# A change to a kernel

A Trainium2 kernel in raw Bass. Each change is traced through the code before it is run; then its result is given, and at the end why.

## The inputs

From the reference program:

~~~python
kernel_name = 'mk_sandwich_d1_jaxref_r8_db61d0'
~~~

The reference program's inputs, by name, type and shape:

~~~text
L0_attn_x: float32 [16, 256, 128]
L0_attn_ln1_g: float32 [2, 128]
L0_attn_ln1_b: float32 [2, 128]
L0_attn_wq: float32 [2, 128, 128]
L0_attn_bq: float32 [2, 128]
L0_attn_wk: float32 [2, 128, 128]
L0_attn_bk: float32 [2, 128]
L0_attn_wv: float32 [2, 128, 128]
L0_attn_bv: float32 [2, 128]
L0_attn_wo: float32 [2, 128, 128]
L0_attn_bo: float32 [2, 128]
L0_attn_ln2_g: float32 [2, 128]
L0_attn_ln2_b: float32 [2, 128]
L0_attn_w1: float32 [2, 128, 512]
L0_attn_b1: float32 [2, 512]
L0_attn_w2: float32 [2, 512, 128]
L0_attn_b2: float32 [2, 128]
L0_attn_lnf_g: float32 [128]
L0_attn_lnf_b: float32 [128]
L0_ffn_w_router: float32 [128, 32]
L0_ffn_w_gate: float32 [32, 128, 128]
L0_ffn_w_up: float32 [32, 128, 128]
L0_ffn_w_down: float32 [32, 128, 128]
~~~

## The kernel

This version passes the check below. Parts that the changes do not touch are left out, as marked.

~~~python
from contextlib import ExitStack
import numpy as np
import concourse.bass as bass
from concourse import mybir
F32 = mybir.dt.float32
BF16 = mybir.dt.bfloat16
U32 = mybir.dt.uint32
ALU = mybir.AluOpType
ACT = mybir.ActivationFunctionType
AX = mybir.AxisListType
P = 128
NB, T = 16, 256
H, HD = 16, 8
L = 2
FF = 512
NCH = FF // P
E, CAP = 32, 160
NT = NB * T // P
HALF = CAP // 2
# ... lines 20 to 24 left out
ROW_PROD = 64
ROW_ALL = 112
ROW_MAX = 113
# ... lines 28 to 34 stand in the diff
    krows = np.zeros((P, T), np.float32)
    for j in range(N_MASK):
        qrows[ROW_MASK + j, [3 * j, P + 1 + 3 * j]] = 1.0
        krows[ROW_MASK + j] = np.where(q < P, np.where(q > 3 * j, BIG, 0.0), np.where(q > P + 1 + 3 * j, BIG, 0.0))
    qrows[ROW_ALL] = (q % 3 == 0) & (q < P)
    krows[ROW_ALL] = np.where(q >= P, BIG, 0.0)
    krows[ROW_MAX:ROW_MAX + 3] = 1.0
# ... lines 42 to 49 stand in the diff
def item_at(n):
    if n < 0 or n > 2 * NB + 3 or n in (1, 3, 2 * NB, 2 * NB + 2):
# ... lines 52 to 54 left out
class Step:
    def __init__(self, s=None, i=None, c=0):
        def at(d):
            if i is None:
                return item_at(s + d)
# ... lines 60 to 73 stand in the diff
        _build(nc, ctx, ins, out)
def _build(nc, ctx, ins, out):
    def sb(name, shape, dt=F32):
        return ctx.enter_context(nc.sbuf_tensor(name, shape, dt))
# ... lines 78 to 80 left out
    def sem(name):
        if name not in sems:
            sems[name] = ctx.enter_context(nc.semaphore(name))
        return sems[name]
    def due(value):
        return not isinstance(value, int) or value > 0
    def hold(eng, value):
        if value is not None and not isinstance(value, int):
            if eng is nc.vector:
# ... lines 90 to 96 stand in the diff
    XR = sb("x_inner", [P, NT * P])
    qst = [sb(f"q_stack{p}", [P, H, T], BF16) for p in range(2)]
    kst = [sb(f"k_stack{p}", [P, H, T], BF16) for p in range(2)]
    vpad = [sb(f"v_pad{p}", [P, 2, H, 32]) for p in range(2)]
    probs = sb("probs", [P, 8, 2 * T])
    hn = sb("hn", [P, 2, P])
    hT = sb("hT", [P, T])
    qk32 = sb("qk32", [P, 2 * T])
    rest = sb("rest", [P, 2 * T])
    parts = sb("parts", [P, 3, 2 * T], BF16)
# ... lines 107 to 110 left out
    yraw = sb("yraw", [P, 2 * T])
    rden = sb("rden", [P, 2 * H])
    yn = sb("yn", [P, 2 * H, HD])
    yT = sb("yT", [P, T])
# ... lines 115 to 120 stand in the diff
    rs = {k: sb(f"rs_{k}", [P, 2, 2]) for k in bn}
    consts = {k: sb(f"c_{k}", [P, v.shape[1]]) for k, v in constants().items()}
    ident = consts["ident"]
# ... lines 124 to 127 left out
    wq = [sb(f"wq{l}", [P, P]) for l in range(L)]
    wk = [sb(f"wk{l}", [P, P]) for l in range(L)]
    wv = [sb(f"wv{l}", [P, P]) for l in range(L)]
# ... lines 131 to 137 stand in the diff
    wr = sb("wr", [P, E])
    zero = sb("zero", [P, 512])
    scratch = sb("scratch", [P, 5])
    wgate = sb("wgate", [P, E, P])
    wup = sb("wup", [P, E, P])
    wdown = sb("wdown", [P, E, P])
    logits = sb("logits", [P, NT * E])
    slot_in = sb("slot_in", [P, NT], U32)
# ... lines 146 to 161 left out
    sm_ps = [ps(f"sm_ps{i}", [P, 2, T]) for i in range(2)]
    pv_ps = ps("pv_ps", [P, 2 * T])
    mt_ps = ps("mt_ps", [P, 2, 512], BF16)
    ma_ps = ps("ma_ps", [P, 512])
    mb_ps = ps("mb_ps", [P, 512])
    block = ctx.enter_context(nc.Block())
    def x_of(buf, b):
        if isinstance(b, int):
            return buf[:, b * 2 * P:(b + 1) * 2 * P]
        return buf[:, bass.ds(b * (2 * P), 2 * P)]
    def tiles(ap):
        return ap.rearrange("p (t c) -> p t c", t=2)
    def tile_of(buf, b, t):
        if isinstance(b, int):
# ... lines 176 to 189 stand in the diff
        buf = (qst[0], qst[1], kst[0], kst[1])[q]
        return buf[0:HALF, :, :].rearrange("p h t -> p (h t)").bitcast(F32).rearrange("p (n c) -> p n c", c=P)
    def sync_tail(sp):
        sp.wait_ge(sem("scattered"), 16 * NT)
        for q in range(4):
            rows = xbuf_d[q * 8 * CAP:(q + 1) * 8 * CAP, :].rearrange("(n p) c -> p n c", p=HALF)
            sp.dma_start(expert_rows(q), rows).then_inc(sem(f"buf_in{q}"), 16)
        for e in range(E):
            sp.wait_ge(sem("y_out"), e + 1)
            rows = ybuf_d[e * CAP:(e + 1) * CAP, :].rearrange("(n p) c -> p n c", p=HALF)
# ... lines 200 to 209 left out
        pool.wait_ge(sem("xt"), NB)
# ... lines 211 to 273 left out
        link(dve.tensor_reduce(small["rev"][:, :], cd, AX.X, ALU.max))
        dve.tensor_tensor(oh, cd, wide(small["rev"][:, :]), ALU.is_equal).then_inc(sem("onehot"), 1)
# ... lines 276 to 279 left out
        for m, bank in enumerate((ma_ps, mb_ps)):
# ... lines 281 to 287 left out
        for m, bank in enumerate(sm_ps):
# ... lines 289 to 300 left out
        link(dve.tensor_tensor(small["to"][:, :], small["slot"][:, :], consts["dump"][:, :], ALU.subtract))
        link(dve.tensor_tensor(small["to"][:, :], small["to"][:, :], small["taken"][:, :], ALU.mult))
        link(dve.tensor_tensor(slot_in[:, :], small["to"][:, :], consts["dump"][:, :], ALU.add))
# ... lines 304 to 340 left out
        pe.wait_ge(sem("xt"), NB)
        pe.wait_ge(sem("exp"), 16 * 2 * NB)
        pe.wait_ge(sem("maxed"), 16 * 2 * NB)
        pe.wait_ge(sem("ffn_out"), 2 * NB)
# ... lines 345 to 355 left out
                pe.wait_ge(sem("gelu"), 4 * 2 * NB)
# ... lines 357 to 367 left out
        for m, bank in enumerate((ma_ps, mb_ps)):
# ... lines 369 to 402 left out
    def _(sp):
        xv = ins["L0_attn_x"].rearrange("b (t p) c -> p (b t) c", p=P)
        xo = XO[:, :].rearrange("p (n c) -> p n c", c=P)
        sp.dma_start(xo[:, 0:2, :], xv[:, 0:2, :]).then_inc(sem("x_first"), 16)
# ... lines 407 to 438 stand in the diff
            sp.dma_start(w[:, :, :], ins["L0_ffn_w_" + name].rearrange("e h f -> h e f")).then_inc(sem("experts_in"), 16)
        sp.wait_ge(sem("zeroed"), 1)
# ... lines 441 to 443 left out
        sp.dma_start(ybuf_d[DUMP:DUMP + P, :], zero[:, 0:P]).then_inc(sem("dram_zero"), 16)
# ... lines 445 to 460 stand in the diff
                         nm_rows[:, g, :]).then_inc(sem(f"max_in{g}"), 16)
        def step(w, _):
            if w.next is not None:
                read_stack(w.next, 1)
            if w.cur is not None:
                max_rows(w.cur, 1)
# ... lines 467 to 479 stand in the diff
                read_stack(w.proj, 0)
        run_steps(sp, step)
        sync_tail(sp)
    @block.gpsimd
    def _(pool):
# ... lines 485 to 495 left out
        pool.wait_ge(sem("scratch"), 1)
        def rstd(key, o, count):
            pool.wait_ge(sem(f"mv_{key}"), count)
            pool.tensor_tensor(rs[key][:, :, 0:1], mv[key][:, :, 1:2], eps_mh[:, :, 0:1], ALU.add).then_inc(sem(f"ve_{key}"), 1)
            pool.wait_ge(sem(f"ve_{key}"), o + 1)
            pool.tensor_tensor(rs[key][:, :, 1:2], rs[key][:, :, 0:1], eps_mh[:, :, 1:2], ALU.pow).then_inc(sem(f"rs_{key}"), 1)
        def normalize(key, o, count, dst, src, done):
            rstd(key, o, count)
            pool.tensor_tensor(dst, src, mv[key][:, :, 0:1].to_broadcast([P, 2, P]), ALU.subtract).then_inc(sem(f"sub_{key}"), 1)
            pool.wait_ge(sem(f"sub_{key}"), o + 1)
            pool.wait_ge(sem(f"rs_{key}"), o + 1)
# ... lines 507 to 521 stand in the diff
                pool.wait_ge(sem("f1_norm"), f + 1)
                pool.tensor_tensor(fin[:, :, :], fin[:, :, :], lnf[:, 0:1, :].to_broadcast([P, 2, P]), ALU.mult).then_inc(sem("f1_g"), 1)
                pool.wait_ge(sem("f1_g"), f + 1)
                pool.tensor_tensor(fin[:, :, :], fin[:, :, :], lnf[:, 1:2, :].to_broadcast([P, 2, P]), ALU.add).then_inc(sem("f1_b"), 1)
            if w.proj is not None:
                o = w.proj.o
                pool.wait_ge(sem("qk32"), o + 1)
# ... lines 529 to 535 stand in the diff
                normalize("f2", f, 2 * f + 2, fin[:, :, :], fin[:, :, :], "f2_norm")
# ... lines 537 to 554 stand in the diff
    def _(dve):
        dve.wait_ge(sem("setup_in"), 16 * N_LOADS)
        dve.tensor_copy(identb[:, :], ident[:, :]).then_inc(sem("dve_const"), 1)
        dve.tensor_copy(trib[:, :], consts["tri"][:, :]).then_inc(sem("dve_const"), 1)
        dve.memset(onesb[:, :], 1.0).then_inc(sem("dve_const"), 1)
        dve.memset(scratch[:, :], 0.0).then_inc(sem("scratch"), 1)
# ... lines 561 to 567 stand in the diff
                    last = dve.tensor_copy(buf[p][0:ROWS, h:h + 4, :],
                                           consts[key][0:ROWS, :].rearrange("p (o t) -> p o t", o=1).to_broadcast([ROWS, 4, T]))
        last.then_inc(sem("stack_const"), 1)
        for l in range(L):
# ... lines 572 to 577 stand in the diff
                src = buf[:, t, :] if b is None else tile_of(buf, b, t)
                dve.bn_stats(bn[key][:, t, :], src).then_inc(sem(f"bn_{key}"), 1)
        def aggregate(key, o):
            dve.wait_ge(sem(f"bn_{key}"), 2 * o + 2)
            hold(dve, o)
            for t in range(2):
                dve.bn_aggr(mv[key][:, t, :], bn[key][:, t, :]).then_inc(sem(f"mv_{key}"), 1)
# ... lines 585 to 587 left out
            dve.wait_ge(sem("maxed"), 16 * item.o + 8 * g + 8)
# ... lines 589 to 599 left out
        def minus_max_rows(item, g):
            c = 2 * item.o + g
            dve.wait_ge(sem("nm_mm"), c + 1)
            if due(16 * item.o):
                dve.wait_ge(sem(f"max_in{g}"), 16 * item.o)
            dve.tensor_copy(nm_rows[:, g, :], mt_ps[0:48, g, 0:P]).then_inc(sem("nm_rows"), 1)
        def step(w, _):
            for j in range(H):
                if w.next is not None:
                    o = w.next.o
                    dve.wait_ge(sem("sm_mm"), 16 * o + j + 1)
# ... lines 611 to 631 stand in the diff
                    src = ma_ps[:, :].rearrange("p (n r) -> p n r", r=32)
                    dve.reciprocal(rden[:, :].rearrange("p (n u) -> p n u", u=2), src[:, :, 16:18]).then_inc(sem("rden"), 1)
                    dve.wait_ge(sem("rden"), a.o + 1)
                    if due(a.o):
                        dve.wait_ge(sem("ynt_mm"), a.o)
                    dve.tensor_tensor(yn[:, :, :].rearrange("p (n u) d -> p n u d", u=2),
# ... lines 638 to 692 stand in the diff
    def _(act):
        def step(w, _):
            for j in range(H):
# ... lines 696 to 707 left out
                    act.activation(yraw[:, :], pv_ps[:, :], ACT.Copy).then_inc(sem("yraw"), 1)
                if j == 1 and w.next is not None:
# ... lines 710 to 714 left out
                    for u in range(2):
                        dst = vpad[c.p][:, :, :, :].rearrange("p t (n u) c -> p t n u c", u=2)[:, :, :, u, 8 * u:8 * u + HD]
# ... lines 717 to 764 stand in the diff
    @block.tensor
    def _(pe):
        pe.wait_ge(sem("setup_in"), 16 * N_LOADS)
# ... lines 768 to 775 stand in the diff
                b = a if masked else 1 - a
                x, y = (kst, qst) if transposed else (qst, kst)
                last = pe.matmul(bank[:, a, b * P:(b + 1) * P], x[item.p][rows, h, a * P:(a + 1) * P],
                                 y[item.p][rows, h, b * P:(b + 1) * P], start=True, stop=True)
            return last
        def weigh(item, q):
            pe.wait_ge(sem("exp"), 16 * item.o + 4 * q + 4)
            if q == 0:
                if due(item.o):
                    pe.wait_ge(sem("yraw"), item.o)
# ... lines 786 to 792 stand in the diff
                                     start=(u == 0 and t == 0), stop=(u == 1 and t == 1),
                                     tile_position=(0, 32 * g), skip_group_check=True)
            last.then_inc(sem("pv_mm"), 1)
        def turn_maxima(item, g):
            c = 2 * item.o + g
            pe.wait_ge(sem("nm_parts"), c + 1)
            if due(c):
# ... lines 800 to 812 stand in the diff
                        pe.wait_ge(sem("v_in"), k.o + 1)
# ... lines 814 to 862 stand in the diff
                        last = pe.transpose(mb_ps[:, t * P:(t + 1) * P], hn[:, t, :], ident[:, :])
# ... lines 864 to 873 stand in the diff
                        last = pe.transpose(ma_ps[:, m * P:(m + 1) * P], yraw[:, n * P:(n + 1) * P], ident[:, :])
                    last.then_inc(sem("yt_mm"), 1)
                if j == 4 and w.proj is not None:
                    c = w.proj
                    pe.wait_ge(sem("hT"), c.o + 1)
                    for side, wt in enumerate((wq, wk)):
                        last = pe.matmul(mb_ps[:, side * T:(side + 1) * T], wt[c.l][:, :], hT[:, :], start=True, stop=True)
# ... lines 881 to 927 stand in the diff
                                 "w1", "b1", "w2", "b2", "lnf_g", "lnf_b")]
# ... lines 929 to 943 left out
~~~

## The check

Each version is built for the chip and then run in the instruction-level simulator with its race detector on. The run must end, and the outputs must be finite and agree with the reference within bounds. A version can fail by a data race, a semaphore race, a deadlock, NaN or inf, wrong values, a read of memory that it has not written, or a refusal by the build. The simulator fills memory that was never written with NaN and refuses most reads of bytes that still belong to an earlier tile.

## Change 1, to the kernel above

~~~diff
--- before.py
+++ after.py
@@ -28,7 +28,7 @@
 ROWS = 116
 BLOCKS = [(0, 0), (0, 1), (0, 2), (1, 0), (1, 1), (2, 0)]
 DUMP = E * CAP
-FIRST_LOOP, LAST_LOOP = 3, 13
+FIRST_LOOP, LAST_LOOP = 4, 13
 def constants():
     q = np.arange(T)
     qrows = np.zeros((P, T), np.float32)
@@ -42,8 +42,10 @@
     ident = np.eye(P, dtype=np.float32)
     tri = np.triu(np.ones((P, P), np.float32))
     rev = np.tile(E - np.arange(E, dtype=np.float32), (P, 1))
+    order = np.arange(P).reshape(2, 2, 4, HD).transpose(0, 2, 1, 3).reshape(-1)
+    perm = np.eye(P, dtype=np.float32)[:, order]
     dump = DUMP + np.arange(NT, dtype=np.float32)[None, :] * P + np.arange(P, dtype=np.float32)[:, None]
-    return {"qrows": qrows, "krows": krows, "ident": ident, "tri": tri, "rev": rev, "dump": dump}
+    return {"qrows": qrows, "krows": krows, "ident": ident, "tri": tri, "rev": rev, "dump": dump, "perm": perm}
 class Item:
     def __init__(self, n, o, b, layer, parity):
         self.n, self.o, self.b, self.l, self.p = n, o, b, layer, parity
@@ -60,14 +62,17 @@
             k = c + d
             b = i + k // 2 if k % 2 == 0 else i + (k - 5) // 2
             return Item(None, 2 * i + (k - 2), b, k % 2, k % 2)
+        self.pre = at(3)
+        self.raw = self.pre if self.pre is not None and self.pre.l == 0 else None
+        self.proj = at(2)
+        self.next = at(1)
         self.cur = at(0)
-        self.next = at(1)
-        self.proj = at(2)
-        raw = at(4)
-        self.raw = raw if raw is not None and raw.l == 0 else None
         self.post = at(-1)
         self.last = at(-2)
-        self.final = self.last if self.last is not None and self.last.l == 1 else None
+        self.old = at(-3)
+        old, oldest = self.old, at(-4)
+        self.final = old if old is not None and old.l == 1 else None
+        self.router = oldest if oldest is not None and oldest.l == 1 else None
 def build(nc, ins, out):
     ctx = ExitStack()
     with ctx:
@@ -90,7 +95,7 @@
                 eng.tensor_copy(scratch[:, 0:1], scratch[:, 1:2])
             else:
                 eng.tensor_tensor(scratch[:, 2:3], scratch[:, 3:4], scratch[:, 4:5], ALU.add)
-    parts_d = [nc.dram_tensor(f"parts_d{p}", (2, 3, HD, H, T), BF16, kind="Internal").ap() for p in range(2)]
+    parts_d = [nc.dram_tensor(f"parts_d{p}", (3, 2, HD, H, T), BF16, kind="Internal").ap() for p in range(2)]
     xbuf_d = nc.dram_tensor("xbuf_d", (DUMP + NB * T, P), F32, kind="Internal").ap()
     ybuf_d = nc.dram_tensor("ybuf_d", (DUMP + P, P), F32, kind="Internal").ap()
     XO = sb("x_outer", [P, NT * P])
@@ -115,6 +120,7 @@
     hn2 = sb("hn2", [P, 2, P])
     h2T = sb("h2T", [P, T])
     gel = sb("gel", [P, NCH, T])
+    w_in = gel[:, :, :].rearrange("p k t -> p (k t)").rearrange("p (n c) -> p n c", c=P)
     fin = sb("fin", [P, 2, P])
     bn = {k: sb(f"bn_{k}", [P, 2, 6]) for k in ("raw", "proj", "post", "f1", "f2", "f3")}
     mv = {k: sb(f"mv_{k}", [P, 2, 2]) for k in bn}
@@ -131,7 +137,7 @@
     wo = [sb(f"wo{l}", [P, P]) for l in range(L)]
     w1 = [sb(f"w1{l}", [P, FF]) for l in range(L)]
     w2 = [sb(f"w2{l}", [P, NCH, P]) for l in range(L)]
-    cols = [sb(f"cols{l}", [P, 7 + NCH]) for l in range(L)]
+    cols = sb("cols", [P, 7 + NCH, L])
     bo_row = [sb(f"bo_row{l}", [P, 2, P]) for l in range(L)]
     b2_row = [sb(f"b2_row{l}", [P, 2, P]) for l in range(L)]
     lnf = sb("lnf", [P, 2, P])
@@ -176,14 +182,14 @@
             return buf[:, (2 * b + t) * P:(2 * b + t + 1) * P]
         return buf[:, bass.ds(b * (2 * P) + t * P, P)]
     def run_steps(eng, step):
-        for s in range(-4, 2 * FIRST_LOOP):
+        for s in range(-3, 2 * FIRST_LOOP):
             step(Step(s), None)
         with eng.Fori(FIRST_LOOP, LAST_LOOP + 1) as i:
             for c in range(2):
                 step(Step(i=i, c=c), (i, c))
-        for s in range(2 * LAST_LOOP + 2, 2 * NB + 6):
+        for s in range(2 * LAST_LOOP + 2, 2 * NB + 8):
             step(Step(s), None)
-    N_LOADS = 6 + L * (4 + 48 + 6 + NCH + 4) + 3
+    N_LOADS = len(consts) + L * (6 + 2 + 1 + 4) + 5 + 3
     def xt_tile(n):
         return XR[:, n * P:(n + 1) * P]
     def expert_rows(q):
@@ -407,32 +413,26 @@
         loads = []
         for k in consts:
             loads.append((consts[k][:, :], ins["const_" + k]))
+        for n, name in ((0, "ln1_g"), (1, "ln1_b"), (4, "ln2_g"), (5, "ln2_b"), (6, "bv")):
+            loads.append((cols[:, n, :].rearrange("p (l o) -> p l o", o=1), ins["L0_attn_" + name].rearrange("l (p o) -> p l o", o=1)))
         for l in range(L):
-            col = lambda name: ins["L0_attn_" + name][l].rearrange("(p o) -> p o", o=1)
             row = lambda name: ins["L0_attn_" + name][l:l + 1, :].to_broadcast([P, P])
-            loads += [(wq[l][:, :], ins["L0_attn_wq"][l]), (wk[l][:, :], ins["L0_attn_wk"][l]),
-                      (w1[l][:, :], ins["L0_attn_w1"][l]),
-                      (w2[l][:, :, :], ins["L0_attn_w2"][l].rearrange("(k p) n -> p k n", p=P))]
-            for s in range(2):
-                for u in range(2):
-                    for g in range(4):
-                        a = 64 * s + 16 * g + 8 * u
-                        c = 64 * s + 32 * u + 8 * g
-                        loads.append((wv[l][:, a:a + HD], ins["L0_attn_wv"][l][:, c:c + HD]))
-                        loads.append((wo[l][a:a + HD, :], ins["L0_attn_wo"][l][c:c + HD, :]))
-                        loads.append((cols[l][a:a + HD, 6:7], col("bv")[c:c + HD, :]))
-            for n, name in enumerate(("ln1_g", "ln1_b", "bq", "bk", "ln2_g", "ln2_b")):
-                loads.append((cols[l][:, n:n + 1], col(name)))
-            for c in range(NCH):
-                loads.append((cols[l][:, 7 + c:8 + c], ins["L0_attn_b1"][l, c * P:(c + 1) * P].rearrange("(p o) -> p o", o=1)))
+            for n, name in ((2, "bq"), (3, "bk")):
+                loads.append((cols[:, n, l:l + 1], ins["L0_attn_" + name][l].rearrange("(h d o) -> d h o", h=H, o=1)))
+            for n, name in enumerate(("wq", "wk", "wv", "wo")):
+                loads.append((w_in[:, 4 * l + n, :], ins["L0_attn_" + name][l]))
+            loads += [(w1[l][:, :], ins["L0_attn_w1"][l]),
+                      (w2[l][:, :, :], ins["L0_attn_w2"][l].rearrange("(k p) n -> p k n", p=P)),
+                      (cols[:, 7:7 + NCH, l:l + 1], ins["L0_attn_b1"][l].rearrange("(k p o) -> p k o", p=P, o=1))]
             for t in range(2):
                 loads.append((bo_row[l][:, t, :], row("bo")))
                 loads.append((b2_row[l][:, t, :], row("b2")))
         loads.append((lnf[:, 0, :], ins["L0_attn_lnf_g"].rearrange("(o c) -> o c", o=1).to_broadcast([P, P])))
         loads.append((lnf[:, 1, :], ins["L0_attn_lnf_b"].rearrange("(o c) -> o c", o=1).to_broadcast([P, P])))
         loads.append((wr[:, :], ins["L0_ffn_w_router"]))
-        for dst, src in loads:
-            sp.dma_start(dst, src).then_inc(sem("setup_in"), 16)
+        with nc.allow_non_contiguous_dma(reason="a vector goes to one element a partition"):
+            for dst, src in loads:
+                sp.dma_start(dst, src).then_inc(sem("setup_in"), 16)
         assert len(loads) == N_LOADS, len(loads)
         sp.dma_start(xo[:, 2:, :], xv[:, 2:, :]).then_inc(sem("x_rest"), 16)
         for w, name in ((wgate, "gate"), (wup, "up"), (wdown, "down")):
@@ -445,16 +445,16 @@
         def read_stack(item, g):
             hs = slice(8 * g, 8 * g + 8)
             d = parts_d[item.p]
+            sp.wait_ge(sem("stack_const"), 1)
+            sp.wait_ge(sem("parts_out"), 16 * item.o + 16)
             if due(16 * item.o - 32 + 8 * g + 8):
                 sp.wait_ge(sem("st_mm"), 16 * item.o - 32 + 8 * g + 8)
-            sp.wait_ge(sem("stack_const"), 1)
-            sp.wait_ge(sem("parts_out"), 96 * item.o + 96)
-            for n, (a, _) in enumerate(BLOCKS):
-                sp.dma_start(qst[item.p][ROW_PROD + 8 * n:ROW_PROD + 8 * n + 8, hs, :],
-                             d[0, a][:, hs, :]).then_inc(sem(f"stack_in{g}"), 16)
-            for n, m in ((0, 3), (3, 2), (5, 1)):
-                sp.dma_start(kst[item.p][ROW_PROD + 8 * n:ROW_PROD + 8 * (n + m), hs, :],
-                             d[1, 0:m].rearrange("a d h t -> (a d) h t")[:, hs, :]).then_inc(sem(f"stack_in{g}"), 16)
+            for n, m, a in ((0, 3, 0), (3, 2, 1), (5, 1, 2)):
+                rows = slice(ROW_PROD + 8 * n, ROW_PROD + 8 * (n + m))
+                q = d[a, 0:1][:, :, hs, :].rearrange("n d h t -> n d (h t)")
+                sp.dma_start(qst[item.p][rows, hs, :], q.to_broadcast([m, HD, 8 * T])).then_inc(sem(f"stack_in{g}"), 16)
+                k = d[0:m, 1][:, :, hs, :].rearrange("n d h t -> n d (h t)")
+                sp.dma_start(kst[item.p][rows, hs, :], k).then_inc(sem(f"stack_in{g}"), 16)
         def max_rows(item, g):
             sp.wait_ge(sem("nm_rows"), 2 * item.o + g + 1)
             sp.dma_start(qst[item.p][ROW_MAX:ROW_MAX + 3, 8 * g:8 * g + 8, :],
@@ -467,13 +467,11 @@
             if w.proj is not None:
                 c = w.proj
                 if isinstance(c.o, int):
-                    if due(144 * (c.o - 1)):
-                        sp.wait_ge(sem("stack_in1"), 144 * (c.o - 1))
+                    if due(96 * (c.o - 1)):
+                        sp.wait_ge(sem("stack_in1"), 96 * (c.o - 1))
                 sp.wait_ge(sem("parts"), c.o + 1)
-                for a in range(3):
-                    for side in range(2):
-                        sp.dma_start(parts_d[c.p][side, a].rearrange("d h t -> h d t"),
-                                     parts[:, a, side * T:(side + 1) * T]).then_inc(sem("parts_out"), 16)
+                sp.dma_start(parts_d[c.p].rearrange("a s d h t -> (d h) (a s) t"),
+                             parts[:, :, :].rearrange("p a (s t) -> p (a s) t", s=2)).then_inc(sem("parts_out"), 16)
             if w.next is not None:
                 max_rows(w.next, 0)
             if w.proj is not None:
@@ -507,15 +505,9 @@
             hold(pool, o)
             pool.tensor_tensor(dst, dst, rs[key][:, :, 1:2].to_broadcast([P, 2, P]), ALU.mult).then_inc(sem(done), 1)
         def step(w, _):
-            if w.proj is not None:
-                o = w.proj.o
-                if due(o):
-                    pool.wait_ge(sem("hn_mm"), o)
-                normalize("proj", o, 2 * o + 2, hn[:, :, :], tiles(x_of(XR, w.proj.b)), "hn")
-            if w.post is not None:
-                a = w.post
-                pool.wait_ge(sem("setup_bo"), L)
-                pool.tensor_tensor(tiles(x_of(XR, a.b)), tiles(x_of(XR, a.b)), bo_row[a.l][:, :, :], ALU.add).then_inc(sem("bo_add"), 1)
+            if w.router is not None:
+                f = w.router.b
+                normalize("f3", f, 2 * f + 2, tiles(x_of(XR, f)), tiles(x_of(XO, f)), "xt")
             if w.final is not None:
                 f = w.final.b
                 normalize("f1", f, 2 * f + 2, fin[:, :, :], tiles(x_of(XR, f)), "f1_norm")
@@ -529,7 +521,12 @@
                 if due(o):
                     pool.wait_ge(sem("part1"), o)
                 pool.tensor_tensor(rest[:, :], qk32[:, :], parts[:, 0, :], ALU.subtract).then_inc(sem("rest"), 1)
-                pool.wait_ge(sem("part1"), o + 1)
+            if w.post is not None:
+                a = w.post
+                pool.wait_ge(sem("setup_bo"), L)
+                pool.tensor_tensor(tiles(x_of(XR, a.b)), tiles(x_of(XR, a.b)), bo_row[a.l][:, :, :], ALU.add).then_inc(sem("bo_add"), 1)
+            if w.proj is not None:
+                pool.wait_ge(sem("part1"), w.proj.o + 1)
                 pool.tensor_tensor(parts[:, 2, :], rest[:, :], parts[:, 1, :], ALU.subtract).then_inc(sem("parts"), 1)
             if w.final is not None:
                 f = w.final.b
@@ -537,18 +534,20 @@
                 pool.wait_ge(sem("f2_norm"), f + 1)
                 hold(pool, f)
                 pool.tensor_tensor(tiles(x_of(XO, f)), tiles(x_of(XO, f)), fin[:, :, :], ALU.add).then_inc(sem("x_attn"), 1)
+            if w.raw is not None:
+                r = w.raw.b
+                normalize("raw", r, 2 * r + 2, tiles(x_of(XR, r)), tiles(x_of(XO, r)), "x_inner")
+            if w.pre is not None:
+                o = w.pre.o
+                if due(o):
+                    pool.wait_ge(sem("hn_mm"), o)
+                normalize("proj", o, 2 * o + 2, hn[:, :, :], tiles(x_of(XR, w.pre.b)), "hn")
             if w.post is not None:
                 a = w.post
                 if due(a.o):
                     pool.wait_ge(sem("hn2_mm"), a.o)
                 normalize("post", a.o, 2 * a.o + 2, hn2[:, :, :], tiles(x_of(XR, a.b)), "hn2")
                 pool.tensor_tensor(tiles(x_of(XR, a.b)), tiles(x_of(XR, a.b)), b2_row[a.l][:, :, :], ALU.add).then_inc(sem("b2_add"), 1)
-            if w.final is not None:
-                f = w.final.b
-                normalize("f3", f, 2 * f + 2, tiles(x_of(XR, f)), tiles(x_of(XO, f)), "xt")
-            if w.raw is not None:
-                r = w.raw.b
-                normalize("raw", r, 2 * r + 2, tiles(x_of(XR, r)), tiles(x_of(XO, r)), "x_inner")
         run_steps(pool, step)
         pool_tail(pool)
     @block.vector
@@ -561,7 +560,15 @@
         dve.memset(nm_parts[:, :, :, :], 0.0).then_inc(sem("scratch"), 1)
         dve.wait_ge(sem("scratch"), 2)
         for l in range(L):
-            dve.tensor_copy(yraw[:, l * P:(l + 1) * P], cols[l][:, 6:7].to_broadcast([P, P])).then_inc(sem("bv_wide"), 1)
+            for n, w in ((0, wq), (1, wk)):
+                dve.tensor_copy(w[l][:, :].rearrange("p (d h) -> p d h", h=H),
+                                w_in[:, 4 * l + n, :].rearrange("p (h d) -> p d h", h=H)).then_inc(sem("w_order"), 1)
+            for s in range(2):
+                half = slice(64 * s, 64 * s + 64)
+                dve.tensor_copy(wv[l][:, half].rearrange("p (g u d) -> p g u d", g=4, u=2),
+                                w_in[:, 4 * l + 2, half].rearrange("p (u g d) -> p g u d", g=4, u=2)).then_inc(sem("w_order"), 1)
+        for l in range(L):
+            dve.tensor_copy(yraw[:, l * P:(l + 1) * P], cols[:, 6, l:l + 1].to_broadcast([P, P])).then_inc(sem("bv_wide"), 1)
         for p in range(2):
             for buf, key in ((qst, "qrows"), (kst, "krows")):
                 for h in range(0, H, 4):
@@ -572,6 +579,9 @@
             dve.wait_ge(sem("bo_mm"), L)
             dve.tensor_tensor(bo_row[l][:, :, :], bo_row[l][:, :, :], ma_ps[:, l * P:(l + 1) * P].rearrange(
                 "p (o c) -> p o c", o=1).to_broadcast([P, 2, P]), ALU.add).then_inc(sem("setup_bo"), 1)
+        for l in range(L):
+            dve.wait_ge(sem("wo_order_mm"), L)
+            dve.tensor_copy(wo[l][:, :], mb_ps[:, l * P:(l + 1) * P]).then_inc(sem("w_order"), 1)
         def stats(key, buf, b):
             hold(dve, b)
             for t in range(2):
@@ -611,21 +621,32 @@
                     dve.tensor_reduce(maxes[w.next.p][:, j, :], sm_ps[j % 2][:, :, :], AX.X, ALU.max).then_inc(sem("maxed"), 1)
                 if j == 0 and w.cur is not None:
                     minus_max(w.cur, 1)
-                if j == 0 and w.proj is not None:
-                    if w.proj.l == 0:
-                        dve.wait_ge(sem("x_inner"), w.proj.b + 1)
-                    if due(w.proj.o):
-                        dve.wait_ge(sem("sub_proj"), w.proj.o)
-                    stats("proj", XR, w.proj.b)
-                if j == 1 and w.proj is not None:
-                    aggregate("proj", w.proj.o)
-                if j == 2 and w.cur is not None:
+                if j == 1 and w.router is not None:
+                    f = w.router.b
+                    dve.wait_ge(sem("x_attn"), f + 1)
+                    if due(f):
+                        dve.wait_ge(sem("sub_f3"), f)
+                    stats("f3", XO, f)
+                    aggregate("f3", f)
+                if j == 1 and w.final is not None:
+                    f = w.final.b
+                    dve.wait_ge(sem("ffn_out"), w.final.o + 1)
+                    if due(f):
+                        dve.wait_ge(sem("sub_f1"), f)
+                    stats("f1", XR, f)
+                    aggregate("f1", f)
+                if j == 3 and w.cur is not None:
                     minus_max_rows(w.cur, 1)
-                if j == 2 and w.last is not None:
-                    e = w.last
-                    dve.wait_ge(sem("w2_mm"), e.o + 1)
-                    dve.wait_ge(sem("b2_add"), e.o + 1)
-                    dve.tensor_tensor(x_of(XR, e.b), ma_ps[:, 0:2 * P], x_of(XR, e.b), ALU.add).then_inc(sem("ffn_out"), 1)
+                if j == 2 and w.raw is not None:
+                    r = w.raw.b
+                    if isinstance(r, int) and r == 0:
+                        dve.wait_ge(sem("x_first"), 16)
+                    elif isinstance(r, int) and r == 1:
+                        dve.wait_ge(sem("x_rest"), 16)
+                    if due(r):
+                        dve.wait_ge(sem("sub_raw"), r)
+                    stats("raw", XO, r)
+                    aggregate("raw", r)
                 if j == 4 and w.post is not None:
                     a = w.post
                     dve.wait_ge(sem("yt_mm"), a.o + 1)
@@ -638,55 +659,44 @@
                                       src[:, :, 0:16].rearrange("p n (u d) -> p n u d", u=2),
                                       rden[:, :].rearrange("p (n u o) -> p n u o", u=2, o=1).to_broadcast([P, H, 2, HD]),
                                       ALU.mult).then_inc(sem("yn"), 1)
-                if j == 5 and w.final is not None:
-                    f = w.final.b
-                    dve.wait_ge(sem("ffn_out"), w.final.o + 1)
-                    if due(f):
-                        dve.wait_ge(sem("sub_f1"), f)
-                    stats("f1", XR, f)
-                    aggregate("f1", f)
-                if j == 6 and w.proj is not None:
+                if j == 7 and w.proj is not None:
                     dve.wait_ge(sem("rest"), w.proj.o + 1)
                     dve.tensor_copy(parts[:, 1, :], rest[:, :]).then_inc(sem("part1"), 1)
                 if j == 8 and w.next is not None:
                     minus_max(w.next, 0)
-                if j == 9 and w.post is not None:
-                    a = w.post
-                    dve.wait_ge(sem("wo_mm"), a.o + 1)
-                    dve.wait_ge(sem("bo_add"), a.o + 1)
-                    dve.tensor_tensor(x_of(XR, a.b), ma_ps[:, 0:2 * P], x_of(XR, a.b), ALU.add).then_inc(sem("attn_out"), 1)
-                    dve.wait_ge(sem("attn_out"), a.o + 1)
-                    if due(a.o):
-                        dve.wait_ge(sem("sub_post"), a.o)
-                    stats("post", XR, a.b)
-                if j == 10 and w.post is not None:
-                    aggregate("post", w.post.o)
-                if j == 10 and w.next is not None:
-                    minus_max_rows(w.next, 0)
-                if j == 11 and w.final is not None:
+                if j == 8 and w.final is not None:
                     f = w.final.b
                     dve.wait_ge(sem("f1_b"), f + 1)
                     if due(f):
                         dve.wait_ge(sem("sub_f2"), f)
                     stats("f2", fin, None)
                     aggregate("f2", f)
-                if j == 15 and w.final is not None:
-                    f = w.final.b
-                    dve.wait_ge(sem("x_attn"), f + 1)
-                    if due(f):
-                        dve.wait_ge(sem("sub_f3"), f)
-                    stats("f3", XO, f)
-                    aggregate("f3", f)
-                if j == 15 and w.raw is not None:
-                    r = w.raw.b
-                    if isinstance(r, int) and r == 0:
-                        dve.wait_ge(sem("x_first"), 16)
-                    elif isinstance(r, int) and r == 1:
-                        dve.wait_ge(sem("x_rest"), 16)
-                    if due(r):
-                        dve.wait_ge(sem("sub_raw"), r)
-                    stats("raw", XO, r)
-                    aggregate("raw", r)
+                if j == 10 and w.next is not None:
+                    minus_max_rows(w.next, 0)
+            if w.last is not None:
+                e = w.last
+                dve.wait_ge(sem("w2_mm"), e.o + 1)
+                dve.wait_ge(sem("b2_add"), e.o + 1)
+                dve.tensor_tensor(x_of(XR, e.b), ma_ps[:, 0:2 * P], x_of(XR, e.b), ALU.add).then_inc(sem("ffn_out"), 1)
+            if w.pre is not None:
+                if w.pre.l == 0:
+                    dve.wait_ge(sem("x_inner"), w.pre.b + 1)
+                elif w.last is not None:
+                    dve.wait_ge(sem("ffn_out"), w.last.o + 1)
+                if due(w.pre.o):
+                    dve.wait_ge(sem("sub_proj"), w.pre.o)
+                stats("proj", XR, w.pre.b)
+                aggregate("proj", w.pre.o)
+            if w.post is not None:
+                a = w.post
+                dve.wait_ge(sem("wo_mm"), a.o + 1)
+                dve.wait_ge(sem("bo_add"), a.o + 1)
+                dve.tensor_tensor(x_of(XR, a.b), ma_ps[:, 0:2 * P], x_of(XR, a.b), ALU.add).then_inc(sem("attn_out"), 1)
+                dve.wait_ge(sem("attn_out"), a.o + 1)
+                if due(a.o):
+                    dve.wait_ge(sem("sub_post"), a.o)
+                stats("post", XR, a.b)
+                aggregate("post", a.o)
         run_steps(dve, step)
         vector_tail(dve)
     @block.scalar
@@ -717,48 +727,48 @@
                         src = ma_ps[:, 0:2 * P].rearrange("p (t n u d) -> p t n u d", t=2, u=2, d=HD)[:, :, :, u, :]
                         last = act.activation(dst, src, ACT.Copy)
                     last.then_inc(sem("v_in"), 1)
-                if j == 3 and w.proj is not None:
+                if j == 2 and w.proj is not None:
                     c = w.proj
                     act.wait_ge(sem("hn_mm"), c.o + 1)
                     if due(c.o):
                         act.wait_ge(sem("v_mm"), c.o)
-                    act.activation(hT[:, :], mb_ps[:, 0:T], ACT.Identity, scale=cols[c.l][:, 0:1],
-                                   bias=cols[c.l][:, 1:2]).then_inc(sem("hT"), 1)
-                if j == 5 and w.proj is not None:
+                    act.activation(hT[:, :], mb_ps[:, 0:T], ACT.Identity, scale=cols[:, 0, c.l:c.l + 1],
+                                   bias=cols[:, 1, c.l:c.l + 1]).then_inc(sem("hT"), 1)
+                if j == 4 and w.proj is not None:
                     c = w.proj
                     act.wait_ge(sem("qk_mm"), c.o + 1)
                     if due(c.o):
                         act.wait_ge(sem("rest"), c.o)
-                    if due(96 * c.o):
-                        act.wait_ge(sem("parts_out"), 96 * c.o)
+                    if due(16 * c.o):
+                        act.wait_ge(sem("parts_out"), 16 * c.o)
                     for side in range(2):
                         half = slice(side * T, (side + 1) * T)
-                        bias = cols[c.l][:, 2 + side:3 + side]
+                        bias = cols[:, 2 + side, c.l:c.l + 1]
                         act.activation(qk32[:, half], mb_ps[:, half], ACT.Identity, bias=bias)
                         last = act.activation(parts[:, 0, half], mb_ps[:, half], ACT.Identity, bias=bias)
                     last.then_inc(sem("qk32"), 1)
-                if j == 7 and w.post is not None:
-                    a = w.post
-                    act.wait_ge(sem("ynt_mm"), a.o + 1)
-                    if due(a.o):
-                        act.wait_ge(sem("wo_mm"), a.o)
-                    act.activation(yT[:, :], mb_ps[:, 0:T], ACT.Copy).then_inc(sem("yT"), 1)
-                if j == 13 and w.post is not None:
-                    a = w.post
+                if j == 6 and w.last is not None:
+                    a = w.last
                     act.wait_ge(sem("hn2_mm"), a.o + 1)
                     if due(2 * a.o):
                         act.wait_ge(sem("u_mm"), 2 * a.o)
-                    act.activation(h2T[:, :], mb_ps[:, 0:T], ACT.Identity, scale=cols[a.l][:, 4:5],
-                                   bias=cols[a.l][:, 5:6]).then_inc(sem("h2T"), 1)
-                if j == 15 and w.post is not None:
-                    a = w.post
+                    act.activation(h2T[:, :], mb_ps[:, 0:T], ACT.Identity, scale=cols[:, 4, a.l:a.l + 1],
+                                   bias=cols[:, 5, a.l:a.l + 1]).then_inc(sem("h2T"), 1)
+                if j == 8 and w.last is not None:
+                    a = w.last
                     if due(a.o):
                         act.wait_ge(sem("w2_mm"), a.o)
                     for c in range(NCH):
                         act.wait_ge(sem("u_mm"), 2 * a.o + 1 + c // 2)
                         src = (ma_ps, mb_ps)[c // 2]
                         act.activation(gel[:, c, :], src[:, (c % 2) * T:(c % 2 + 1) * T], ACT.Gelu,
-                                       bias=cols[a.l][:, 7 + c:8 + c]).then_inc(sem("gelu"), 1)
+                                       bias=cols[:, 7 + c, a.l:a.l + 1]).then_inc(sem("gelu"), 1)
+                if j == 13 and w.post is not None:
+                    a = w.post
+                    act.wait_ge(sem("ynt_mm"), a.o + 1)
+                    if due(a.o):
+                        act.wait_ge(sem("wo_mm"), a.o)
+                    act.activation(yT[:, :], mb_ps[:, 0:T], ACT.Copy).then_inc(sem("yT"), 1)
         act.wait_ge(sem("setup_in"), 16 * N_LOADS)
         run_steps(act, step)
         scalar_tail(act)
@@ -768,8 +778,12 @@
         pe.wait_ge(sem("dve_const"), 3)
         pe.wait_ge(sem("bv_wide"), L)
         for l in range(L):
-            pe.matmul(ma_ps[:, l * P:(l + 1) * P], yraw[:, l * P:(l + 1) * P], wo[l][:, :],
+            pe.matmul(ma_ps[:, l * P:(l + 1) * P], yraw[:, l * P:(l + 1) * P], w_in[:, 4 * l + 3, :],
                       start=True, stop=True).then_inc(sem("bo_mm"), 1)
+            pe.matmul(mb_ps[:, l * P:(l + 1) * P], consts["perm"][:, :], w_in[:, 4 * l + 3, :],
+                      start=True, stop=True).then_inc(sem("wo_order_mm"), 1)
+        pe.wait_ge(sem("setup_bo"), L)
+        pe.wait_ge(sem("w_order"), 5 * L)
         def scores(bank, item, h, maxima, masked, transposed):
             rows = slice(0 if masked else ROW_PROD, ROWS if maxima else ROW_MAX)
             for a in range(2):
@@ -786,7 +800,7 @@
             s, u = q // 2, q % 2
             for t in range(2):
                 for g in range(4):
-                    h = 16 * 0 + 8 * s + 4 * u + g
+                    h = 8 * s + 4 * u + g
                     last = pe.matmul(pv_ps[32 * g:32 * g + 32, s * T:(s + 1) * T],
                                      vpad[item.p][:, t, 8 * s + 2 * g + u, :],
                                      probs[:, h % 8, t * T:(t + 1) * T],
@@ -800,13 +814,21 @@
                 pe.wait_ge(sem("nm_rows"), c)
             pe.transpose(mt_ps[:, g, 0:P], nm_parts[:, g, :, :].rearrange("p a b -> p (a b)"),
                          identb[:, :]).then_inc(sem("nm_mm"), 1)
+        def row_scores(k, h):
+            if h % 8 == 0:
+                if due(96 * (k.o + 1)):
+                    pe.wait_ge(sem(f"stack_in{h // 8}"), 96 * (k.o + 1))
+            if due(16 * k.o + h - 1):
+                pe.wait_ge(sem("maxed"), 16 * k.o + h - 1)
+            scores(sm_ps[h % 2], k, h, False, True, False)
+            scores(sm_ps[h % 2], k, h, False, False, False).then_inc(sem("sm_mm"), 1)
         def step(w, _):
             for j in range(H):
                 if w.cur is not None:
                     k = w.cur
                     if j % 8 == 0:
-                        if due(144 * (k.o + 1)):
-                            pe.wait_ge(sem(f"stack_in{j // 8}"), 144 * (k.o + 1))
+                        if due(96 * (k.o + 1)):
+                            pe.wait_ge(sem(f"stack_in{j // 8}"), 96 * (k.o + 1))
                         if due(16 * (k.o + 1)):
                             pe.wait_ge(sem(f"max_in{j // 8}"), 16 * (k.o + 1))
                     if j == 0:
@@ -814,49 +836,33 @@
                     if due(16 * k.o + j - 1):
                         pe.wait_ge(sem("exp"), 16 * k.o + j - 1)
                     scores(st_ps[j % 2], k, j, True, True, True)
-                if w.next is not None:
-                    k = w.next
-                    if j % 8 == 0:
-                        if due(144 * (k.o + 1)):
-                            pe.wait_ge(sem(f"stack_in{j // 8}"), 144 * (k.o + 1))
-                    if due(16 * k.o + j - 1):
-                        pe.wait_ge(sem("maxed"), 16 * k.o + j - 1)
-                    scores(sm_ps[j % 2], k, j, False, True, False)
-                    scores(sm_ps[j % 2], k, j, False, False, False).then_inc(sem("sm_mm"), 1)
+                if w.next is not None and j <= 10:
+                    row_scores(w.next, j)
                 if w.cur is not None:
                     scores(st_ps[j % 2], w.cur, j, True, False, True).then_inc(sem("st_mm"), 1)
+                if w.next is not None and j in (10, 11, 12):
+                    for h in {10: (11, 12, 13), 11: (14,), 12: (15,)}[j]:
+                        row_scores(w.next, h)
                 if j == 1 and w.post is not None:
                     weigh(w.post, 3)
-                if j == 1 and w.cur is not None:
-                    turn_maxima(w.cur, 1)
                 if j == 1 and w.next is not None:
                     c = w.next
                     if w.last is not None:
-                        pe.wait_ge(sem("gelu"), 4 * w.last.o + 2)
+                        pe.wait_ge(sem("attn_out"), w.last.o + 1)
                     else:
                         if due(c.o):
                             pe.wait_ge(sem("v_in"), c.o)
-                        if w.post is not None and due(w.post.o):
-                            pe.wait_ge(sem("ffn_out"), w.post.o)
+                        if w.old is not None:
+                            pe.wait_ge(sem("ffn_out"), w.old.o + 1)
                     for t in range(2):
                         last = pe.matmul(ma_ps[:, t * P:(t + 1) * P], hT[:, t * P:(t + 1) * P], wv[c.l][:, :],
                                          start=True, stop=True)
                     last.then_inc(sem("v_mm"), 1)
-                if j == 2 and w.last is not None:
-                    e = w.last
-                    if w.next is not None:
-                        pe.wait_ge(sem("v_in"), w.next.o + 1)
-                    pe.wait_ge(sem("gelu"), 4 * e.o + 4)
-                    for t in range(2):
-                        for c in range(NCH):
-                            last = pe.matmul(ma_ps[:, t * P:(t + 1) * P], gel[:, c, t * P:(t + 1) * P],
-                                             w2[e.l][:, c, :], start=(c == 0), stop=(c == NCH - 1))
-                    last.then_inc(sem("w2_mm"), 1)
+                if j == 2 and w.cur is not None:
+                    turn_maxima(w.cur, 1)
                 if j == 2 and w.proj is not None:
                     c = w.proj
-                    if w.last is not None:
-                        pe.wait_ge(sem("gelu"), 4 * w.last.o + 4)
-                    elif due(c.o):
+                    if due(c.o):
                         pe.wait_ge(sem("qk32"), c.o)
                     pe.wait_ge(sem("hn"), c.o + 1)
                     for t in range(2):
@@ -864,10 +870,12 @@
                     last.then_inc(sem("hn_mm"), 1)
                 if j == 3 and w.post is not None:
                     a = w.post
-                    if due(a.o):
-                        pe.wait_ge(sem("ffn_out"), a.o)
-                    if w.last is None and w.next is not None:
+                    if w.next is not None:
                         pe.wait_ge(sem("v_in"), w.next.o + 1)
+                    elif w.last is not None:
+                        pe.wait_ge(sem("attn_out"), w.last.o + 1)
+                    elif w.old is not None:
+                        pe.wait_ge(sem("ffn_out"), w.old.o + 1)
                     pe.wait_ge(sem("yraw"), a.o + 1)
                     for n in range(4):
                         m = 2 * (n % 2) + n // 2
@@ -881,47 +889,63 @@
                     last.then_inc(sem("qk_mm"), 1)
                 if j == 5 and w.cur is not None:
                     weigh(w.cur, 0)
-                if j == 6 and w.post is not None:
-                    a = w.post
+                if j == 6 and w.last is not None:
+                    a = w.last
                     if w.proj is not None:
                         pe.wait_ge(sem("qk32"), w.proj.o + 1)
+                    pe.wait_ge(sem("hn2"), a.o + 1)
+                    for t in range(2):
+                        last = pe.transpose(mb_ps[:, t * P:(t + 1) * P], hn2[:, t, :], ident[:, :])
+                    last.then_inc(sem("hn2_mm"), 1)
+                if j == 8 and w.last is not None:
+                    a = w.last
+                    if w.post is not None:
+                        pe.wait_ge(sem("yn"), w.post.o + 1)
+                    elif w.next is not None:
+                        pe.wait_ge(sem("v_in"), w.next.o + 1)
                     else:
-                        if due(4 * a.o):
-                            pe.wait_ge(sem("gelu"), 4 * a.o)
-                        if w.next is not None:
+                        pe.wait_ge(sem("attn_out"), a.o + 1)
+                    pe.wait_ge(sem("h2T"), a.o + 1)
+                    for m, bank in enumerate((ma_ps, mb_ps)):
+                        for c in range(2):
+                            last = pe.matmul(bank[:, c * T:(c + 1) * T], w1[a.l][:, (2 * m + c) * P:(2 * m + c + 1) * P],
+                                             h2T[:, :], start=True, stop=True)
+                        last.then_inc(sem("u_mm"), 1)
+                if j == 9 and w.cur is not None:
+                    weigh(w.cur, 1)
+                if j == 9 and w.next is not None:
+                    turn_maxima(w.next, 0)
+                if j == 12 and w.last is not None:
+                    e = w.last
+                    pe.wait_ge(sem("gelu"), 4 * e.o + 4)
+                    for t in range(2):
+                        for c in range(NCH):
+                            last = pe.matmul(ma_ps[:, t * P:(t + 1) * P], gel[:, c, t * P:(t + 1) * P],
+                                             w2[e.l][:, c, :], start=(c == 0), stop=(c == NCH - 1))
+                    last.then_inc(sem("w2_mm"), 1)
+                if j == 13 and w.cur is not None:
+                    weigh(w.cur, 2)
+                if j == 13 and w.post is not None:
+                    a = w.post
+                    if w.last is None:
+                        if w.proj is not None:
+                            pe.wait_ge(sem("qk32"), w.proj.o + 1)
+                        elif w.next is not None:
                             pe.wait_ge(sem("qk32"), w.next.o + 1)
                     pe.wait_ge(sem("yn"), a.o + 1)
                     yv = yn[:, :, :].rearrange("p (t m) d -> p t (m d)", t=2)
                     for t in range(2):
                         last = pe.transpose(mb_ps[:, t * P:(t + 1) * P], yv[:, t, :], ident[:, :])
                     last.then_inc(sem("ynt_mm"), 1)
-                if j == 8 and w.post is not None:
+                if j == 15 and w.post is not None:
                     a = w.post
+                    if w.last is not None:
+                        pe.wait_ge(sem("ffn_out"), w.last.o + 1)
                     pe.wait_ge(sem("yT"), a.o + 1)
                     for t in range(2):
                         last = pe.matmul(ma_ps[:, t * P:(t + 1) * P], yT[:, t * P:(t + 1) * P], wo[a.l][:, :],
                                          start=True, stop=True)
                     last.then_inc(sem("wo_mm"), 1)
-                if j == 9 and w.cur is not None:
-                    weigh(w.cur, 1)
-                if j == 9 and w.next is not None:
-                    turn_maxima(w.next, 0)
-                if j == 12 and w.post is not None:
-                    a = w.post
-                    pe.wait_ge(sem("hn2"), a.o + 1)
-                    for t in range(2):
-                        last = pe.transpose(mb_ps[:, t * P:(t + 1) * P], hn2[:, t, :], ident[:, :])
-                    last.then_inc(sem("hn2_mm"), 1)
-                if j == 13 and w.cur is not None:
-                    weigh(w.cur, 2)
-                if j == 14 and w.post is not None:
-                    a = w.post
-                    pe.wait_ge(sem("h2T"), a.o + 1)
-                    for m, bank in enumerate((ma_ps, mb_ps)):
-                        for c in range(2):
-                            last = pe.matmul(bank[:, c * T:(c + 1) * T], w1[a.l][:, (2 * m + c) * P:(2 * m + c + 1) * P],
-                                             h2T[:, :], start=True, stop=True)
-                        last.then_inc(sem("u_mm"), 1)
         run_steps(pe, step)
         tensor_tail(pe)
 _INS = ["L0_attn_" + n for n in ("x", "ln1_g", "ln1_b", "wq", "bq", "wk", "bk", "wv", "bv", "wo", "bo", "ln2_g", "ln2_b",
~~~

### Trace

1. The hunks in order.
- FIRST_LOOP 3→4. `constants()` gains `perm` [128,128].
- `Step` gets `pre`=+3, `raw` = `pre` if layer 0, `old`=-3, `final` from -3, `router` from -4.
- `parts_d` becomes (3,2,HD,H,T). `w_in` is a view of `gel`. `cols` becomes one [P,11,L] tile.
- `run_steps` covers -3..39. `N_LOADS` is a new formula.
- SP: the setup loads, `read_stack` (6 DMAs, 96), one `parts_out` DMA.
- Pool: stages reordered. DVE: setup copies into `wq/wk/wv/wo`, stages moved, three stages after the j loop.
- ACT: j2 hT, j4 qk32, j6 h2T and j8 gelu (now `last`), j13 yT.
- PE: setup matmuls into `ma_ps`/`mb_ps`, `row_scores` ahead of j, new stations and waits on `ma_ps`/`mb_ps`.

2. Item numbering. Valid n are 0, 2, 4..31, 33, 35. Even n is layer 0 with b=n/2; odd n is layer 1 with b=(n-5)/2. The loop covers s=8..27, so `at` reaches n=4..30, where o=n-2 is regular. With c=1, `router` has k=-3 and b=i-4, which is 0 at i=4. Step -3 has `pre`=0 and step 39 has `router`=35. The bounds fit.

3. Loads. Per layer: 2 biases + 4 weights + w1, w2, b1 + 4 rows = 13, matching `6 + 2 + 1 + 4`. The five column loads and three final loads match `+ 5 + 3`, with 7 constants in `len(consts)`. `w_in` needs 8·128=1024 columns and `gel` has 4·256=1024. How `const_perm` reaches `ins` is in lines left out; the loader iterates `consts` generically.

4. Weight order. `wq` gets column d·16+h from h·8+d; the bias load `"(h d o) -> d h o"` gives the same order. `parts_d[c.p].rearrange("a s d h t -> (d h) (a s) t")` then has d stride H·T and h stride T, so partition d·16+h lands at (d,h). `wv` puts source (u,g,d) at (g,u,d), the old a=64s+16g+8u from c=64s+32u+8g. For `wo`, `perm[k,m]`=1 at k=order[m], so the matmul gives row order[m], the same map. The bo product uses unpermuted bv and unpermuted wo, which is the same sum.

5. Setup ordering. Is `wo` ready, and are the banks free, before step work? `w_order` counts 2+2+1 per layer, 10 in all. PE waits `setup_bo` 2 and `w_order` 10. DVE reads `ma_ps` only after `bo_mm` 2 and `mb_ps` after `wo_order_mm` 2, so PE is not writing a bank while it is read. The second `start=True` in a bank clears bits, not data, as the Trainium skill's PSUM page says. ACT first overwrites `gel` after `u_mm`, which PE issues after those waits. Closed.

6. `read_stack` shapes. Destination [24,8,256] against source [3,8,2048]: 49152 elements each, in the order row=n·8+d. The retained `max_rows` DMA pairs [3,8,256] with [48,128], so unequal shapes of equal count can be accepted. The destination keeps its partitions in dim 0, as the Trainium skill's DMA page demands, and only the source repeats. Blocks a=0,0,0,1,1,2 for q and 0..m-1 for k match `BLOCKS`.

7. Can `stack_in` counts mix between items? Group 0 of item o is issued after `parts` o+1, which follows PE's j=4 `qk_mm` in that step. PE waited for item o-1's 96·o at h=0 before that (an earlier step where `next` is None). Group 1 of item o waits `st_mm` 16o-16, that is, item o-2 through head 15, which in a full step is issued after PE's h=8 wait for item o-1. For o=1 the wait is not due, but `parts` 2 was waited in step 0 and item 0's group 1 was waited on in step -1. Likely closed. In the loop, `parts_d` is overwritten with no explicit wait, but PE's h=8 wait on 96·(o-1) in the previous step precedes `qk_mm`, `qk32` and `parts`. `parts_out` is one DMA per item, and ACT waits 16·o before refilling `parts`.

8. `ma_ps` through a full step: v (j1) → `v_in`; yt (j3) waits it → `yn`; u (j8) waits `yn` → gelu; w2 (j12) waits `gelu` 4o+4 → `ffn_out`; wo (j15) waits `ffn_out` → `attn_out`; the next v waits `attn_out` of `last`. Does a gap step break it? With no `last`, v waits `v_in` c.o and `ffn_out` of `old`. With no `next`, yt waits `attn_out` or `ffn_out`. With no `post`, u waits `v_in` of `next`, or `attn_out`. Each names that bank's last reader.

9. `mb_ps`: hn (j2) → hT; qk (j4) waits `hT`; hn2 (j6) waits `qk32`; u (j8) waits `h2T`; ynt (j13) follows the gelu wait at j12; wo at j15 waits `yT`, so the next hn is safe. At s=1, ynt takes `qk32` of `next` (item 2). At s=34 it takes item 35. At s=36 nothing is waited, but step 35's w2 waited gelu and earlier users were drained. Closed.

10. Is there a cycle? DVE's tail waits `w2_mm` (PE j12), `x_inner` (pool raw, fed by DVE j2) and `wo_mm` (PE j15). PE j15 needs `ffn_out`, which DVE does first in the tail. Row heads are all issued by PE j12, so DVE can leave its loop. PE j10 issues heads 11–13; head 13 needs `maxed` 16o+12, so DVE must pass j=10, whose `minus_max_rows` needs `nm_mm` from PE j9, already issued. PE j9 needs `nm_parts` from DVE j8, taken before f2. DVE j7 needs `rest`, from ACT j4's qk32. DVE j8's f2 needs `f1_b`, from pool after DVE j1. DVE j3 needs PE j2. Pool: f3, f1, rest, bo, parts, f2, raw, proj, post; rest waits `qk32` from ACT j4 and bo only `setup_bo`, the others are each fed by an earlier DVE stage. No cycle.

11. Row banks: head h reuses `sm_ps[h % 2]` after `maxed` 16o+h-1, so head h-2 is reduced. `mt_ps` halves share one bank, yet `turn_maxima` waits `nm_rows` c, so each half is evacuated first.

12. Layer crossing. Layer 1 item n has `pre` at s=n-3, where `last` is n-5=2b, its own layer 0. DVE writes `ffn_out`, waits `last.o + 1`, then takes stats. Pool reads XR only after `mv_proj`. For layer 0, DVE waits `x_inner` b+1, so pool's own write and read are ordered too. Is `hn` reused too early? Pool waits `hn_mm` o, produced at PE j2 of the same step.

13. Late stages. `router` waits `x_attn` f+1, made one step earlier; f3 overwrites XR of f after f1's readers finished. `hn2` waits `hn2_mm` a.o, given by `last` at PE j6. `h2T`, `gel`, `yT` and `yn` keep their reuse waits on `u_mm`, `w2_mm`, `wo_mm` and `ynt_mm`. hT is overwritten only after `v_mm` c.o, and v of `next` runs at j1, before it.

14. Space grows by 512 bytes a partition for `perm`; no total can be formed from the printed lines. All printed suspicions close. The riskiest new access is the wo product into `ma_ps` after w2, closed by `pe.wait_ge(sem("ffn_out"), w.last.o + 1)`. The forecast is a pass, with the unseen lines the remaining doubt.

Verdict before the run: it passes the check (chance of passing: 85 in 100).

### Result

The version failed with a data race.

~~~text
RaceCondition: Single-core race (core 0)
WRITE(scratch) without proper synchronization with prior op WRITE(scratch) which is DVE instruction #383, but this WRITE is only synchronized with DVE instructions through #382.
Prior Instruction I-2448 : DVE TensorCopy wait:S[bn_f3]>=R[DVE_tmp_2255] out=[dt.float32@scratch_set:[[5, 128], [1, 1]]] in=[dt.float32@scratch_set+1:[[5, 128], [1, 1]]] 
Current Instruction I-2458 : DVE TensorCopy wait:S[sub_raw]>=R[DVE_tmp_2455] out=[dt.float32@scratch_set:[[5, 128], [1, 1]]] in=[dt.float32@scratch_set+1:[[5, 128], [1, 1]]] 
~~~

## Why change 1 failed

Another version passed the same check. Against the failing version:

~~~diff
--- before.py
+++ after.py
@@ -89,12 +89,15 @@
         return sems[name]
     def due(value):
         return not isinstance(value, int) or value > 0
+    n_holds = [0]
     def hold(eng, value):
         if value is not None and not isinstance(value, int):
+            n_holds[0] += 1
+            to = scratch[:, n_holds[0]:n_holds[0] + 1]
             if eng is nc.vector:
-                eng.tensor_copy(scratch[:, 0:1], scratch[:, 1:2])
+                eng.tensor_copy(to, scratch[:, 0:1])
             else:
-                eng.tensor_tensor(scratch[:, 2:3], scratch[:, 3:4], scratch[:, 4:5], ALU.add)
+                eng.tensor_tensor(to, scratch[:, 0:1], scratch[:, 0:1], ALU.add)
     parts_d = [nc.dram_tensor(f"parts_d{p}", (3, 2, HD, H, T), BF16, kind="Internal").ap() for p in range(2)]
     xbuf_d = nc.dram_tensor("xbuf_d", (DUMP + NB * T, P), F32, kind="Internal").ap()
     ybuf_d = nc.dram_tensor("ybuf_d", (DUMP + P, P), F32, kind="Internal").ap()
@@ -143,7 +146,7 @@
     lnf = sb("lnf", [P, 2, P])
     wr = sb("wr", [P, E])
     zero = sb("zero", [P, 512])
-    scratch = sb("scratch", [P, 5])
+    scratch = sb("scratch", [P, 64])
     wgate = sb("wgate", [P, E, P])
     wup = sb("wup", [P, E, P])
     wdown = sb("wdown", [P, E, P])
@@ -446,8 +449,9 @@
             hs = slice(8 * g, 8 * g + 8)
             d = parts_d[item.p]
             sp.wait_ge(sem("stack_const"), 1)
-            sp.wait_ge(sem("parts_out"), 16 * item.o + 16)
-            if due(16 * item.o - 32 + 8 * g + 8):
+            if g == 0:
+                sp.wait_ge(sem("parts_out"), 16 * item.o + 16)
+            if (g == 1 or isinstance(item.o, int)) and due(16 * item.o - 32 + 8 * g + 8):
                 sp.wait_ge(sem("st_mm"), 16 * item.o - 32 + 8 * g + 8)
             for n, m, a in ((0, 3, 0), (3, 2, 1), (5, 1, 2)):
                 rows = slice(ROW_PROD + 8 * n, ROW_PROD + 8 * (n + m))
~~~

The rule comes from the message: a second write to the same bytes needs synchronization with the first, even when DVE issues both. In the loop, `hold` on DVE always writes `scratch[:, 0:1]`.

I-2448 waits on `bn_f3`, so it is the hold in `aggregate("f3", f)`. I-2458 waits on `sub_raw`, so it is the hold in `stats("raw", XO, r)`. With c=1, `router` has k=-3 (layer 1) and `raw` has k=4 (layer 0), so both run in one step, at j=1 and j=2.

The `bn_f3` wait covers DVE through #382. Before the raw hold, DVE waits `sm_mm` 16·o+3. PE's head 2 waited only `maxed` 16·o+1, the j=0 reduction, issued before the f3 block. The `sub_raw` wait concerns an earlier raw item. Nothing covers #383.

Both old blocks stood at j=15, but `final` at -2 fell in c=1 and `raw` at +4 in c=0, so parity kept them apart.

The repair's `n_holds` column per hold and the 64-wide `scratch` remove the shared destination, curing this overlap. Only the checker objects: by the code, `scratch` is memset to 0.0 and both copies write zero over zero, so either order leaves the same bytes.

The trace in hindsight. Step 14's "All printed suspicions close" is false: no step visited `hold`. Step 10 placed raw at DVE j2 and named f3 only as a pool stage fed by an earlier DVE stage, and it tested only for a cycle, and step 13 followed f3's data without its dummy write. The assumption was that consecutive DVE instructions need no order of their own.

Printed code showed otherwise: `eng.tensor_copy(scratch[:, 0:1], scratch[:, 1:2])` is one fixed destination, called by both `stats` and `aggregate`. `aggregate` itself waits on `bn_{key}` from its own engine, a sign that program order is not counted. The Trainium skill's VectorE page also says that the DRAIN does not make a same-engine read-after-write safe. Step 2 already had `router` at k=-3 for c=1; working out `raw` at k=4 for the same c would have put the two together. Step 11's own count, `maxed` 16o+h-1, gives 16o+1 at h=2, too old to cover f3.

To carry over. When a schedule change moves stages into the same loop step, list the helper writes that share a scratch destination on one engine and find, for each adjacent pair, a wait that covers the first write.
